# A change to a kernel

A Trainium2 kernel in raw Bass. Each change is traced through the code before it is run; then its result is given, and at the end why.

## The inputs

The reference program's inputs, by name, type and shape:

~~~text
x: float32 [2, 256, 128]
ctx_1024: float32 [2, 512, 128]
mask_1x1xSxS2_ik1: int32 [1, 1, 256, 512]
L0_attn_Wq: float32 [128, 1024]
L0_attn_bq: float32 [1024]
L0_attn_Wk: float32 [128, 1024]
L0_attn_bk: float32 [1024]
L0_attn_Wv: float32 [128, 1024]
L0_attn_bv: float32 [1024]
L0_attn_Wo: float32 [1024, 128]
L0_attn_bo: float32 [128]
L0_xattn_Wq: float32 [128, 128]
L0_xattn_bq: float32 [128]
L0_xattn_Wk: float32 [128, 128]
L0_xattn_bk: float32 [128]
L0_xattn_Wv: float32 [128, 128]
L0_xattn_bv: float32 [128]
L0_xattn_Wo: float32 [128, 128]
L0_xattn_bo: float32 [128]
L0_ffn_gate_w: float32 [128, 8]
L0_ffn_w_gate: float32 [8, 128, 256]
L0_ffn_w_up: float32 [8, 128, 256]
L0_ffn_w_down: float32 [8, 256, 128]
L0_ffn_ws_gate: float32 [128, 256]
L0_ffn_ws_up: float32 [128, 256]
L0_ffn_ws_down: float32 [256, 128]
~~~

## The kernel

This version passes the check below.

~~~python
from contextlib import ExitStack
import concourse.bass as bass
from concourse import mybir
F32 = mybir.dt.float32
BF16 = mybir.dt.bfloat16
ALU = mybir.AluOpType
ACT = mybir.ActivationFunctionType
AX = mybir.AxisListType
P = 128
B, S, D = 2, 256, 128
C = S // P
NC_ = B * C
T = B * S
H1, HD1 = 16, 64
NP = H1 // 2
H2, HD2 = 16, 8
SK = 512
KC = SK // P
TK = B * SK
PARTS = 3
KSTACK = PARTS * PARTS * HD2
HG = 4
NG = H2 // HG
CW = P // HG
NE, FF = 8, 256
FC = FF // P
EPS = 1e-5
MASKED = 1e30
BANK = 512
SCALE1 = 1.0 / 8.0
SCALE2 = float(HD2) ** -0.5
PT_SLOTS = 6
PT_BANK, O_BANK, MID_BANK = 4, 6, 7
N_SELF = B * NP
N_CROSS = B * H2
LAG_T, LAG_V = 2, 3
LAST_G = N_SELF + N_CROSS + LAG_V + 1
BETWEEN = {
    11: [("wo", 0, 0), ("wo", 0, 1), ("residual", 0, 0)],
    12: [("x_hat", 0, 0), ("turn", 0, 0), ("turned", 0, 0)],
    13: [("q", 0, 0), ("parts", 0, 0)],
    N_SELF + 3: [("wo", 1, 0)],
    N_SELF + 4: [("wo", 1, 1)],
    N_SELF + 5: [("residual", 1, 0)],
    N_SELF + 6: [("x_hat", 1, 0)],
    N_SELF + 7: [("turn", 1, 0)],
    N_SELF + 8: [("turned", 1, 0)],
    N_SELF + 9: [("q", 1, 0)],
    N_SELF + 10: [("parts", 1, 0)],
    N_SELF + 22: [("wo2", 0, 0)],
    N_SELF + 23: [("residual2", 0, 0)],
    N_SELF + 24: [("x_hat2", 0, 0)],
    N_SELF + 25: [("turn2", 0, 0)],
    N_SELF + 26: [("turned2", 0, 0)],
    N_SELF + 27: [("gate", 0, 0)],
    N_SELF + 28: [("shift", 0, 0)],
    N_SELF + 29: [("gate_exp", 0, 0)],
}
N_FFN = B * (NE + 1)
FFN_BETWEEN = {
    0: [("wo2", 1, 0), ("residual2", 1, 0)],
    1: [("x_hat2", 1, 0), ("weights", 0, 0)],
    2: [("turn2", 1, 0), ("turned2", 1, 0)],
    3: [("gate", 1, 0)],
    4: [("shift", 1, 0), ("gate_exp", 1, 0)],
    6: [("weights", 1, 0)],
}
def items():
    out = [("ctx_t", 0, "act"), ("ctx_t", 1, "act"), ("kx", 0, "act"), ("kx", 1, "act"),
           ("vx", 0, "act"), ("vx", 1, "act"), ("x_t", 0, "act")]
    for p in range(NP):
        out += [("q", p, "act"), ("k", p, "dve")]
    return out
ITEMS = items()
V_BANKS = (4, 5, 6, 7)
V_ITEMS = {g: [(c, half) for c in (2 * g, 2 * g + 1) for half in (0, 1)] for g in range(NC_ // 2)}
def evacuated(j):
    engine = ITEMS[j][2]
    return engine, sum(1 for x in ITEMS[:j + 1] if x[2] == engine)
def index_of(kind, which):
    return [x[:2] for x in ITEMS].index((kind, which))
def build(nc, a, out):
    with ExitStack() as ctx:
        def sb(name, shape, dt=F32):
            return ctx.enter_context(nc.sbuf_tensor(name, shape, dt))
        def sem(name):
            return ctx.enter_context(nc.semaphore(name))
        ps = ctx.enter_context(nc.psum_tensor("ps", [P, 8, BANK], F32))
        ident = sb("ident", [P, P])
        x_in = sb("x_in", [P, NC_, D])
        x_bo = sb("x_bo", [P, NC_, D])
        x1 = sb("x1", [P, NC_, D])
        x1_bo = x_bo
        x2 = x_in
        bo1 = sb("bo1", [P, D])
        bo2 = sb("bo2", [P, D])
        stats = sb("stats", [P, NC_, 6])
        mean_var = sb("mean_var", [P, NC_, 2])
        var_eps = sb("var_eps", [P, NC_])
        minus_half = sb("minus_half", [P, NC_])
        rstd = sb("rstd", [P, NC_])
        x_hat = sb("x_hat", [P, NC_, D])
        x_hat_t = sb("x_hat_t", [P, T])
        w_in1 = sb("w_in1", [P, 3, H1 * HD1])
        wq1, wk1, wv1 = (w_in1[:, i, :] for i in range(3))
        wo1 = sb("wo1", [P, NP, D])
        biases = sb("biases", [P, 3 * NP + 2])
        bias1 = biases[:, 0:3 * NP].rearrange("p (i n) -> p i n", i=3)
        bias2 = biases[:, 3 * NP:3 * NP + 2]
        bq1_s = sb("bq1_s", [P, NP])
        q1_t = sb("q1_t", [P, NP, T])
        k1_t = sb("k1_t", [P, NP, T])
        v1 = sb("v1", [P, NC_, H1 * HD1])
        o1_t = sb("o1_t", [P, NP, T])
        low1 = sb("low1", [P, 2, 2, C])
        sum1 = sb("sum1", [P, 2, 2, C])
        rec1 = sb("rec1", [P, 2, 2, C])
        prob1 = sb("prob1", [P, 3, 2, C * S])
        prob1_t = sb("prob1_t", [P, 2, 2, C * S])
        prob1_flat = prob1[:, :, :, :].rearrange("p a r n -> p (a r n)")
        prob1_t_flat = prob1_t[:, :, :, :].rearrange("p a r n -> p (a r n)")
        k2_parts = prob1_flat[:, 0:PARTS * TK // 2].bitcast(BF16).rearrange("p (j t) -> p j t", j=PARTS)
        mask_in = prob1_t_flat[:, 0:C * SK].bitcast(mybir.dt.int32).rearrange("p (c k) -> p c k", c=C)
        ctx_in = prob1_t_flat[:, C * SK:C * SK + B * KC * D].rearrange("p (c d) -> p c d", d=D)
        context = sb("context", [P, 3, TK])
        ctx_t, k2_t, k2_rest = (context[:, i, :] for i in range(3))
        wq2 = sb("wq2", [P, D])
        wk2 = sb("wk2", [P, D])
        wv2 = sb("wv2", [P, D])
        wo2 = sb("wo2", [P, NG, D])
        bv2 = sb("bv2", [P, NG])
        mask_add = sb("mask_add", [P, C, SK])
        q2_t = sb("q2_t", [P, S])
        q2_rest = sb("q2_rest", [P, S])
        q2_parts = sb("q2_parts", [P, PARTS, S], BF16)
        k2_stack = sb("k2_stack", [KSTACK, H2, TK], BF16)
        q2_stack = sb("q2_stack", [KSTACK, H2, T], BF16)
        v2 = sb("v2", [P, B * KC, H2, CW])
        low2 = sb("low2", [P, 2, C])
        sum2 = sb("sum2", [P, 2, C, HG])
        rec2 = sb("rec2", [P, 2, C, HG])
        rec2_wide = sb("rec2_wide", [P, 2, C, P])
        o_rec = sb("o_rec", [P, 2, S])
        def attn_tile(t, i):
            return t[:, 2 * i:2 * i + 2, :].rearrange("p a n -> p (a n)")
        score2 = [attn_tile(q1_t, i).rearrange("p (c k) -> p c k", c=C) for i in (0, 1)]
        prob2 = [attn_tile(*x).rearrange("p (c k) -> p c k", c=C) for x in ((q1_t, 2), (q1_t, 3), (k1_t, 0))]
        prob2_t = [attn_tile(k1_t, 1)]
        prob2_t += [prob1_flat[:, i * KC * S:(i + 1) * KC * S] for i in range(3)]
        prob2_t += [prob1_t_flat[:, i * KC * S:(i + 1) * KC * S] for i in range(2)]
        prob2_t = [x.rearrange("p (k t) -> p k t", t=S) for x in prob2_t]
        o2_t = k1_t[:, 4:8, :]
        gate_w = sb("gate_w", [P, NE])
        wg, wu = (t[:, :, :].rearrange("p a n -> p (a n)")[:, 0:(NE + 1) * FF].rearrange("p (e f) -> p e f", f=FF)
                  for t in (w_in1, context))
        wd = v1[:, :, :].rearrange("p c n -> p (c n)")[:, 0:(NE + 1) * FC * D]\
            .rearrange("p (e f n) -> p e f n", e=NE + 1, f=FC)
        silu = [q1_t[:, i, :] for i in (0, 1)]
        hid = [q1_t[:, i, :].rearrange("p (f t) -> p f t", f=FC) for i in (2, 3)]
        y_part = [k1_t[:, 2 + i, 0:C * D].rearrange("p (c n) -> p c n", c=C) for i in (0, 1)]
        acc = k1_t[:, 0, :].rearrange("p (c n) -> p c n", c=NC_)
        y_out = k1_t[:, 1, :].rearrange("p (c n) -> p c n", c=NC_)
        rank = sb("rank", [P, NC_, NE])
        logit = sb("logit", [P, NC_, NE])
        gate_e = sb("gate_e", [P, NC_, NE])
        gate_s = sb("gate_s", [P, NC_, NE])
        pick = sb("pick", [P, NC_, NE])
        pick1 = sb("pick1", [P, NC_, NE])
        pick2 = sb("pick2", [P, NC_, NE])
        rest = sb("rest", [P, NC_, NE])
        w_e = sb("w_e", [P, NC_, NE])
        col = sb("col", [P, 6, NC_])
        k2_dram = nc.dram_tensor("k2_dram", [PARTS, D, TK], BF16, kind="Internal").ap()
        q2_dram = nc.dram_tensor("q2_dram", [B, PARTS, D, S], BF16, kind="Internal").ap()
        d_x, d_ctx, d_wk2, d_wv2, d_wq2 = map(sem, ("d_x", "d_ctx", "d_wk2", "d_wv2", "d_wq2"))
        d_wq1, d_wk1, d_wv1, d_wo1 = map(sem, ("d_wq1", "d_wk1", "d_wv1", "d_wo1"))
        d_bias, d_mask, d_bo, d_pad, d_ffn, d_wd = map(sem, ("d_bias", "d_mask", "d_bo", "d_pad", "d_ffn", "d_wd"))
        d_kdram, d_kstack, d_out = map(sem, ("d_kdram", "d_kstack", "d_out"))
        d_qdram = [sem(f"d_qdram{b}") for b in range(B)]
        d_qstack = [sem(f"d_qstack{b}") for b in range(B)]
        s_pad0, s_const, s_ident = map(sem, ("s_pad0", "s_const", "s_ident"))
        s_dve, s_pool = map(sem, ("s_dve", "s_pool"))
        s_v = sem("s_v")
        s_vev = {0: sem("s_vev_act"), 1: sem("s_vev_dve")}
        s_item = sem("s_item")
        s_ev = {"act": sem("s_ev_act"), "dve": sem("s_ev_dve")}
        s_bq = sem("s_bq")
        s_var, s_rstd, s_xhat, s_xhat_ps, s_xhat_t = map(sem, ("s_var", "s_rstd", "s_xhat", "s_xhat_ps", "s_xhat_t"))
        s_kparts, s_qparts, s_maskadd = map(sem, ("s_kparts", "s_qparts", "s_maskadd"))
        s_xbo, s_x1, s_x1bo, s_x2 = map(sem, ("s_xbo", "s_x1", "s_x1bo", "s_x2"))
        s_score1, s_low1, s_exp1, s_rec1, s_norm1 = map(sem, ("s_score1", "s_low1", "s_exp1", "s_rec1", "s_norm1"))
        s_turn1, s_pt1, s_pv1, s_o1 = map(sem, ("s_turn1", "s_pt1", "s_pv1", "s_o1"))
        s_wo, s_q2ps = map(sem, ("s_wo", "s_q2ps"))
        s_wide2 = sem("s_wide2")
        s_score2, s_low2, s_exp2, s_rec2 = map(sem, ("s_score2", "s_low2", "s_exp2", "s_rec2"))
        s_turn2a, s_turn2b, s_pt2a, s_pt2b = map(sem, ("s_turn2a", "s_turn2b", "s_pt2a", "s_pt2b"))
        s_orec_ps, s_orec, s_o2 = map(sem, ("s_orec_ps", "s_orec", "s_o2"))
        s_logit, s_lshift, s_gexp, s_we = map(sem, ("s_logit", "s_lshift", "s_gexp", "s_we"))
        s_g, s_u, s_silu, s_hid, s_y, s_ypart, s_acc = map(sem, (
            "s_g", "s_u", "s_silu", "s_hid", "s_y", "s_ypart", "s_acc"))
        def chunks(ap):
            return ap.rearrange("b (c p) d -> p (b c) d", p=P)
        block = ctx.enter_context(nc.Block())
        @block.sync
        def _(sp):
            def load(dst, src, s):
                sp.dma_start(dst, src).then_inc(s, 16)
            load(x_in[:, :, :], chunks(a["x"]), d_x)
            load(ctx_in, chunks(a["ctx_1024"]), d_ctx)
            load(wk2[:, :], a["L0_xattn_Wk"], d_wk2)
            load(wq1, a["L0_attn_Wq"], d_wq1)
            load(wk1, a["L0_attn_Wk"], d_wk1)
            load(wv2[:, :], a["L0_xattn_Wv"], d_wv2)
            load(wv1, a["L0_attn_Wv"], d_wv1)
            load(mask_in, a["mask_1x1xSxS2_ik1"].rearrange("a b (c p) k -> p (a b c) k", p=P), d_mask)
            load(wq2[:, :], a["L0_xattn_Wq"], d_wq2)
            load(wo1[:, :, :], a["L0_attn_Wo"].rearrange("(p r) n -> r p n", r=P), d_wo1)
            sp.wait_ge(s_kparts, 1)
            load(k2_dram.rearrange("j r t -> r j t"), k2_parts, d_kdram)
            sp.wait_ge(d_kdram, 16)
            for j in range(PARTS):
                for i in range(PARTS):
                    r = (j * PARTS + i) * HD2
                    load(k2_stack[r:r + HD2, :, :], k2_dram[j].rearrange("(d h) t -> d h t", d=HD2), d_kstack)
            sp.wait_ge(s_v, NC_ * 2)
            load(wg[:, 0:NE, :], a["L0_ffn_w_gate"].rearrange("e d f -> d e f"), d_ffn)
            load(wu[:, 0:NE, :], a["L0_ffn_w_up"].rearrange("e d f -> d e f"), d_ffn)
            load(wg[:, NE, :], a["L0_ffn_ws_gate"], d_ffn)
            load(wu[:, NE, :], a["L0_ffn_ws_up"], d_ffn)
            load(gate_w[:, :], a["L0_ffn_gate_w"], d_ffn)
            for b in range(B):
                sp.wait_ge(s_qparts, b + 1)
                load(q2_dram[b].rearrange("i r t -> r i t"), q2_parts[:, :, :], d_qdram[b])
                sp.wait_ge(d_qdram[b], 16)
                for j in range(PARTS):
                    r = j * PARTS * HD2
                    load(q2_stack[r:r + PARTS * HD2, :, b * S:(b + 1) * S],
                         q2_dram[b].rearrange("i (d h) t -> (i d) h t", d=HD2), d_qstack[b])
                if b == 0:
                    sp.wait_ge(s_pv1, N_SELF)
                    load(wd[:, 0:NE, :, :], a["L0_ffn_w_down"].rearrange("e (f r) n -> r e f n", r=P), d_wd)
                    load(wd[:, NE, :, :], a["L0_ffn_ws_down"].rearrange("(f r) n -> r f n", r=P), d_wd)
            out_c = chunks(out)
            for b in range(B):
                sp.wait_ge(s_ypart, (b + 1) * (NE + 1))
                load(out_c[:, b * C:(b + 1) * C, :], y_out[:, b * C:(b + 1) * C, :], d_out)
            sp.wait_ge(d_out, 16 * B)
        @block.gpsimd
        def _(pool):
            chain = [0]
            def link(ins):
                chain[0] += 1
                ins.then_inc(s_pool, 1)
                pool.wait_ge(s_pool, chain[0])
            link(nc.gpsimd.memset(ident[:, :], 0.0))
            nc.gpsimd.affine_select(out=ident[:, :], in_=ident[:, :], compare_op=ALU.not_equal, fill=1.0,
                                    base=0, pattern=[[-1, P]], channel_multiplier=1).then_inc(s_ident, 1)
            link(nc.gpsimd.memset(minus_half[:, :], -0.5))
            def reciprocal_std(k, first, count):
                pool.wait_ge(s_var, k + 1)
                link(nc.gpsimd.tensor_scalar(var_eps[:, first:first + count], mean_var[:, first:first + count, 1],
                                             EPS, None, ALU.add))
                nc.gpsimd.tensor_tensor(rstd[:, first:first + count], var_eps[:, first:first + count],
                                        minus_half[:, first:first + count], ALU.pow).then_inc(s_rstd, 1)
            reciprocal_std(0, 0, NC_)
            nc.gpsimd.memset(wo2[:, :, :], 0.0).then_inc(s_pad0, 1)
            nc.gpsimd.memset(bv2[:, :], 0.0).then_inc(s_pad0, 1)
            nc.gpsimd.memset(v2[:, :, :, :], 0.0).then_inc(s_const, 1)
            for e in range(NE):
                nc.gpsimd.memset(rank[:, :, e], float(NE - e)).then_inc(s_const, 1)
            pool.dma_start(bo1[:, :], a["L0_attn_bo"].rearrange("(o n) -> o n", o=1).to_broadcast([P, D])).then_inc(d_bo, 16)
            pool.dma_start(bo2[:, :], a["L0_xattn_bo"].rearrange("(o n) -> o n", o=1).to_broadcast([P, D])).then_inc(d_bo, 16)
            pool.wait_ge(s_pad0, 2)
            for g in range(HG):
                rows = slice(CW * g, CW * g + HD2)
                pool.dma_start(wo2[rows, :, :], a["L0_xattn_Wo"].rearrange("(k g d) n -> g d k n", g=HG, d=HD2)[g]
                               ).then_inc(d_pad, 16)
                pool.dma_start(bv2[rows, :], a["L0_xattn_bv"][g]
                               ).then_inc(d_pad, 16)
            pool.wait_ge(d_x, 16)
            pool.wait_ge(d_bo, 32)
            for c in range(NC_):
                nc.gpsimd.tensor_tensor(x_bo[:, c, :], x_in[:, c, :], bo1[:, :], ALU.add).then_inc(s_xbo, 1)
            def add_bo2(b):
                pool.wait_ge(s_x1, b + 1)
                for c in range(b * C, (b + 1) * C):
                    nc.gpsimd.tensor_tensor(x1_bo[:, c, :], x1[:, c, :], bo2[:, :], ALU.add).then_inc(s_x1bo, 1)
            def divide1(s):
                for r in range(2):
                    pool.wait_ge(s_rec1, 2 * s + r + 1)
                    pr = prob1[:, s % 3, r, :].rearrange("p (c i) -> p c i", c=C)
                    nc.gpsimd.tensor_tensor(pr, pr, rec1[:, s % 2, r, :].unsqueeze(2).to_broadcast([P, C, S]),
                                            ALU.mult).then_inc(s_norm1, 1)
            def widen(k):
                pool.wait_ge(s_rec2, k + 1)
                if k >= 2:
                    pool.wait_ge(s_orec_ps, k - 1)
                nc.gpsimd.tensor_copy(rec2_wide[:, k % 2, :, :].rearrange("p c (g d) -> p c g d", g=HG),
                                      rec2[:, k % 2, :, :].unsqueeze(3).to_broadcast([P, C, HG, CW])
                                      ).then_inc(s_wide2, 1)
            def divide2(k):
                b, hg = divmod(k, NG)
                pool.wait_ge(s_orec, k + 1)
                o = o2_t[:, hg, b * S:(b + 1) * S]
                link(nc.gpsimd.tensor_tensor(o, o_rec[:, 0, :], o_rec[:, 1, :], ALU.mult))
                nc.gpsimd.tensor_scalar(o, o, bv2[:, hg:hg + 1], None, ALU.add).then_inc(s_o2, 1)
            pool.wait_ge(d_pad, 32 * HG)
            for g in range(LAST_G + 2):
                n = g - N_SELF
                if n >= HG and n % HG == 0 and n <= N_CROSS:
                    widen(n // HG - 1)
                if 1 <= g <= N_SELF:
                    divide1(g - 1)
                for kind, b, _ in BETWEEN.get(g, ()):
                    if kind == "residual":
                        reciprocal_std(1 + b, b * C, C)
                        add_bo2(b)
                    elif kind == "residual2":
                        reciprocal_std(3 + b, b * C, C)
                if n >= 2 * HG and n % HG == 0 and n <= N_CROSS + HG:
                    divide2(n // HG - 2)
            reciprocal_std(4, C, C)
            for i in range(N_FFN):
                b, k = divmod(i, NE + 1)
                if 1 <= k < NE:
                    pool.wait_ge(s_ypart, i + 1)
                    if k > 1:
                        pool.wait_ge(s_acc, b * (NE - 1) + k - 1)
                    sums = acc[:, b * C:(b + 1) * C, :]
                    nc.gpsimd.tensor_tensor(sums, sums, y_part[k % 2], ALU.add).then_inc(s_acc, 1)
        @block.scalar
        def _(act):
            act.dma_start(biases[:, :], a["biases"]).then_inc(d_bias, 16)
            act.wait_ge(d_bias, 16)
            nc.scalar.mul(bq1_s[:, :], bias1[:, 0, :], -SCALE1).then_inc(s_bq, 1)
            def evacuate(j, kind, which):
                act.wait_ge(s_item, j + 1)
                bank = ps[:, j % 8, :]
                if kind == "ctx_t":
                    ins = nc.scalar.copy(ctx_t[:, which * BANK:(which + 1) * BANK], bank)
                elif kind == "kx":
                    ins = nc.scalar.activation(k2_t[:, which * BANK:(which + 1) * BANK], bank, ACT.Identity,
                                               bias=bias2[:, 1:2])
                elif kind == "vx":
                    if which == 0:
                        act.wait_ge(s_const, 1 + NE)
                    ins = nc.scalar.copy(v2[:, which * KC:(which + 1) * KC, :, 0:HD2],
                                         bank.rearrange("p (c h d) -> p c h d", c=KC, h=H2))
                elif kind == "x_t":
                    ins = nc.scalar.copy(x_hat_t[:, :], bank)
                elif kind == "q":
                    if which == 0:
                        act.wait_ge(s_bq, 1)
                    ins = nc.scalar.activation(q1_t[:, which, :], bank, ACT.Identity,
                                               bias=bq1_s[:, which:which + 1], scale=-SCALE1)
                ins.then_inc(s_ev["act"], 1)
            for j, (kind, which, engine) in enumerate(ITEMS):
                if engine == "act":
                    evacuate(j, kind, which)
            def x_hat_evac(k, b):
                act.wait_ge(s_xhat_ps, k)
                nc.scalar.copy(x_hat_t[:, b * S:(b + 1) * S], ps[:, MID_BANK, 0:S]).then_inc(s_xhat_t, 1)
            act.wait_ge(d_kdram, 16)
            def between(what):
                kind, b, _ = what
                if kind == "turned":
                    x_hat_evac(1 + b, b)
                elif kind == "turned2":
                    x_hat_evac(3 + b, b)
                elif kind == "gate_exp":
                    act.wait_ge(s_lshift, b + 1)
                    nc.scalar.activation(gate_e[:, b * C:(b + 1) * C, :], logit[:, b * C:(b + 1) * C, :], ACT.Exp
                                         ).then_inc(s_gexp, 1)
            def exp1(s):
                for r in range(2):
                    act.wait_ge(s_low1, 2 * s + r + 1)
                    if s >= 2:
                        act.wait_ge(s_rec1, 2 * (s - 2) + r + 1)
                    if s >= 3:
                        act.wait_ge(s_turn1, 2 * (s - 3) + r + 1)
                    for c in range(C):
                        e = nc.scalar.activation(prob1[:, s % 3, r, c * S:(c + 1) * S],
                                                 ps[:, 2 * (s % 2) + r, c * S:(c + 1) * S], ACT.Exp,
                                                 bias=low1[:, s % 2, r, c:c + 1], scale=-1.0,
                                                 accum_out=sum1[:, s % 2, r, c:c + 1])
                    e.then_inc(s_exp1, 1)
            def exp2(n):
                for c in range(C):
                    act.wait_ge(s_low2, C * n + c + 1)
                    if n >= 3 and c == 0:
                        act.wait_ge(s_turn2b, n - 2)
                    if n % HG == 0 and c == 0 and n >= 2 * HG:
                        act.wait_ge(s_rec2, n // HG - 1)
                    nc.scalar.activation(prob2[n % 3][:, c, :], score2[n % 2][:, c, :], ACT.Exp,
                                         bias=low2[:, n % 2, c:c + 1], scale=-1.0,
                                         accum_out=sum2[:, n // HG % 2, c, n % HG:n % HG + 1]
                                         ).then_inc(s_exp2, 1)
            for g in range(LAST_G + 2):
                n = g - N_SELF
                for i, (c, half) in enumerate(V_ITEMS.get(g, ())):
                    if half == 0:
                        act.wait_ge(s_v, len(V_BANKS) * g + i + 1)
                        nc.scalar.copy(v1[:, c, 0:BANK], ps[:, V_BANKS[i], :]).then_inc(s_vev[0], 1)
                for what in BETWEEN.get(g, ()):
                    between(what)
                if g < N_SELF:
                    exp1(g)
                if 0 <= n < N_CROSS:
                    exp2(n)
                if 0 <= g - LAG_V < N_SELF:
                    b, p = divmod(g - LAG_V, NP)
                    act.wait_ge(s_pv1, g - LAG_V + 1)
                    nc.scalar.activation(o1_t[:, p, b * S:(b + 1) * S], ps[:, O_BANK, 0:S], ACT.Identity,
                                         bias=bias1[:, 2, p:p + 1]).then_inc(s_o1, 1)
                if 0 <= n - LAG_T < N_CROSS:
                    act.wait_ge(s_turn2b, n - LAG_T + 1)
                    nc.scalar.copy(prob2_t[(n - LAG_T) % PT_SLOTS][:, 2:4, :],
                                   ps[:, PT_BANK + 1, :].rearrange("p (k t) -> p k t", k=2)).then_inc(s_pt2b, 1)
                if n >= 2 * HG and n % HG == 0:
                    k = n // HG - 2
                    act.wait_ge(s_orec_ps, k + 1)
                    if k >= 1:
                        act.wait_ge(s_o2, k)
                    nc.scalar.copy(o_rec[:, :, :], ps[:, O_BANK, :].rearrange("p (a t) -> p a t", a=2)
                                   ).then_inc(s_orec, 1)
            for i in range(N_FFN):
                act.wait_ge(s_g, i + 1)
                if i >= 2:
                    act.wait_ge(s_hid, i - 1)
                nc.scalar.activation(silu[i % 2], ps[:, i % 2, :], ACT.Silu).then_inc(s_silu, 1)
                for what in FFN_BETWEEN.get(i, ()):
                    between(what)
        @block.tensor
        def _(pe):
            mm, turn = nc.tensor.matmul, nc.tensor.transpose
            pe.wait_ge(s_ident, 1)
            for j, (kind, which, _) in enumerate(ITEMS):
                bank = ps[:, j % 8, :]
                if j >= 8:
                    engine, value = evacuated(j - 8)
                    pe.wait_ge(s_ev[engine], value)
                if kind == "ctx_t":
                    if which == 0:
                        pe.wait_ge(d_ctx, 16)
                    for c in range(KC):
                        last = turn(bank[:, c * P:(c + 1) * P], ctx_in[:, which * KC + c, :], ident[:, :])
                elif kind == "kx":
                    if which == 0:
                        pe.wait_ge(d_wk2, 16)
                        pe.wait_ge(s_ev["act"], 2)
                    last = mm(bank, wk2[:, :], ctx_t[:, which * BANK:(which + 1) * BANK], start=True, stop=True)
                elif kind == "vx":
                    if which == 0:
                        pe.wait_ge(d_wv2, 16)
                    for c in range(KC):
                        t = (which * KC + c) * P
                        last = mm(bank[:, c * P:(c + 1) * P], ctx_t[:, t:t + P], wv2[:, :], start=True, stop=True)
                elif kind == "x_t":
                    pe.wait_ge(s_xhat, 1)
                    for c in range(NC_):
                        last = turn(bank[:, c * P:(c + 1) * P], x_hat[:, c, :], ident[:, :])
                else:
                    if which == 0:
                        pe.wait_ge(d_wq1 if kind == "q" else d_wk1, 16)
                    if kind == "q" and which == 0:
                        pe.wait_ge(s_ev["act"], evacuated(index_of("x_t", 0))[1])
                    w = wq1 if kind == "q" else wk1
                    last = mm(bank, w[:, which * P:(which + 1) * P], x_hat_t[:, :], start=True, stop=True)
                last.then_inc(s_item, 1)
            def out_proj1(b, c):
                if b == 0:
                    pe.wait_ge(d_wo1, 16)
                pe.wait_ge(s_o1, NP * (b + 1))
                t = b * S + c * P
                for p in range(NP):
                    last = mm(ps[:, MID_BANK, c * P:(c + 1) * P], o1_t[:, p, t:t + P], wo1[:, p, :],
                              start=p == 0, stop=p == NP - 1)
                if c == C - 1:
                    last.then_inc(s_wo, 1)
            def out_proj2(b):
                if b == 0:
                    pe.wait_ge(d_pad, 32 * HG)
                else:
                    pe.wait_ge(s_lshift, 1)
                pe.wait_ge(s_o2, NG * (b + 1))
                for c in range(C):
                    t = b * S + c * P
                    for hg in range(NG):
                        last = mm(ps[:, MID_BANK, c * P:(c + 1) * P], o2_t[:, hg, t:t + P], wo2[:, hg, :],
                                  start=hg == 0, stop=hg == NG - 1)
                last.then_inc(s_wo, 1)
            def turn_x_hat(k, b):
                pe.wait_ge(s_xhat, k + 1)
                for c in range(C):
                    last = turn(ps[:, MID_BANK, c * P:(c + 1) * P], x_hat[:, b * C + c, :], ident[:, :])
                last.then_inc(s_xhat_ps, 1)
            def query2(b):
                if b == 0:
                    pe.wait_ge(d_wq2, 16)
                pe.wait_ge(s_xhat_t, b + 1)
                mm(ps[:, MID_BANK, S:2 * S], wq2[:, :], x_hat_t[:, b * S:(b + 1) * S],
                   start=True, stop=True).then_inc(s_q2ps, 1)
            def gate(b):
                if b == 0:
                    pe.wait_ge(d_ffn, 16 * 5)
                pe.wait_ge(s_xhat_t, 3 + b)
                for c in range(C):
                    t = b * S + c * P
                    last = mm(ps[:, MID_BANK, S + c * NE:S + (c + 1) * NE], x_hat_t[:, t:t + P], gate_w[:, :],
                              start=True, stop=True)
                last.then_inc(s_logit, 1)
            def between(what):
                kind, b, c = what
                if kind == "wo":
                    out_proj1(b, c)
                elif kind == "turn":
                    turn_x_hat(1 + b, b)
                elif kind == "q":
                    query2(b)
                elif kind == "wo2":
                    out_proj2(b)
                elif kind == "turn2":
                    turn_x_hat(3 + b, b)
                elif kind == "gate":
                    gate(b)
            def scores1(s):
                b, p = divmod(s, NP)
                for r in range(2):
                    if s >= 2:
                        pe.wait_ge(s_exp1, 2 * (s - 2) + r + 1)
                    rows = slice(HD1 * r, HD1 * (r + 1))
                    for c in range(C):
                        last = mm(ps[:, 2 * (s % 2) + r, c * S:(c + 1) * S],
                                  q1_t[rows, p, b * S + c * P:b * S + (c + 1) * P],
                                  k1_t[rows, p, b * S:(b + 1) * S], start=True, stop=True)
                    last.then_inc(s_score1, 1)
            def values1(s):
                b, p = divmod(s, NP)
                pe.wait_ge(s_pt1, 2 * (s + 1))
                if s >= 1:
                    pe.wait_ge(s_o1, s)
                for c in range(C):
                    for r in range(2):
                        h = 2 * p + r
                        last = mm(ps[HD1 * r:HD1 * (r + 1), O_BANK, 0:S],
                                  v1[:, b * C + c, h * HD1:(h + 1) * HD1],
                                  prob1_t[:, s % 2, r, c * S:(c + 1) * S], start=c == 0, stop=c == C - 1)
                last.then_inc(s_pv1, 1)
            def turn1(s):
                for r in range(2):
                    pe.wait_ge(s_norm1, 2 * s + r + 1)
                    if s >= 1:
                        pe.wait_ge(s_pt1, 2 * (s - 1) + r + 1)
                    else:
                        pe.wait_ge(s_vev[r], NC_)
                    for c in range(C):
                        for i in range(C):
                            last = turn(ps[:, PT_BANK + r, i * S + c * P:i * S + (c + 1) * P],
                                        prob1[:, s % 3, r, c * S + i * P:c * S + (i + 1) * P], ident[:, :])
                    last.then_inc(s_turn1, 1)
            def scores2(n):
                b, h = divmod(n, H2)
                if n == 0:
                    pe.wait_ge(d_kstack, 16 * PARTS * PARTS)
                if h == 0:
                    pe.wait_ge(d_qstack[b], 16 * PARTS)
                for c in range(C):
                    if n >= 2:
                        pe.wait_ge(s_low2, C * (n - 2) + c + 1)
                    else:
                        pe.wait_ge(s_exp1, 2 * (N_SELF - 2 + n) + c + 1)
                    t = b * S + c * P
                    mm(ps[:, 2 * (n % 2) + c, :], q2_stack[:, h, t:t + P],
                       k2_stack[:, h, b * SK:(b + 1) * SK], start=True, stop=True).then_inc(s_score2, 1)
            def values2(k, half):
                b, hg = divmod(k, NG)
                if half == 0:
                    pe.wait_ge(s_pt2a, HG * (k + 1))
                    pe.wait_ge(s_pt2b, HG * (k + 1))
                    if k >= 1:
                        pe.wait_ge(s_orec, k)
                    else:
                        pe.wait_ge(s_o1, N_SELF)
                for kc in (2 * half, 2 * half + 1):
                    for g in range(HG):
                        mm(ps[CW * g:CW * (g + 1), O_BANK, 0:S], v2[:, b * KC + kc, HG * hg + g, :],
                           prob2_t[(HG * k + g) % PT_SLOTS][:, kc, :], start=kc == 0, stop=kc == KC - 1)
                if half == 1:
                    pe.wait_ge(s_wide2, k + 1)
                    for c in range(C):
                        last = turn(ps[:, O_BANK, S + c * P:S + (c + 1) * P], rec2_wide[:, k % 2, c, :], ident[:, :])
                    last.then_inc(s_orec_ps, 1)
            def turn2(n):
                pe.wait_ge(s_exp2, C * (n + 1))
                for half, done, free in ((0, s_turn2a, s_pt2a), (1, s_turn2b, s_pt2b)):
                    if n >= 1:
                        pe.wait_ge(free, n)
                    else:
                        pe.wait_ge(s_pt1, 2 * N_SELF)
                    for k2 in range(2):
                        kc = 2 * half + k2
                        for c in range(C):
                            last = turn(ps[:, PT_BANK + half, k2 * S + c * P:k2 * S + (c + 1) * P],
                                        prob2[n % 3][:, c, kc * P:(kc + 1) * P], ident[:, :])
                    last.then_inc(done, 1)
            def values_of_tokens(g):
                for i, (c, half) in enumerate(V_ITEMS[g]):
                    if g == 0:
                        if i == 0:
                            pe.wait_ge(d_wv1, 16)
                    else:
                        pe.wait_ge(s_vev[half], 2 * (g - 1) + i // 2 + 1)
                    mm(ps[:, V_BANKS[i], :], x_hat_t[:, c * P:(c + 1) * P],
                       wv1[:, half * BANK:(half + 1) * BANK], start=True, stop=True).then_inc(s_v, 1)
            pe.wait_ge(s_ev["act"], evacuated(index_of("q", NP - 1))[1])
            pe.wait_ge(s_ev["dve"], evacuated(index_of("k", NP - 1))[1])
            for g in range(LAST_G + 1):
                n = g - N_SELF
                if g < N_SELF:
                    scores1(g)
                if 0 <= n < N_CROSS:
                    scores2(n)
                if g in V_ITEMS:
                    values_of_tokens(g)
                for what in BETWEEN.get(g, ()):
                    between(what)
                if 0 <= g - LAG_V < N_SELF:
                    values1(g - LAG_V)
                if n >= HG + LAG_V:
                    k, half = divmod(n - LAG_V, HG)
                    if half < 2 and 1 <= k <= B * NG:
                        values2(k - 1, half)
                if 0 <= g - LAG_T < N_SELF:
                    turn1(g - LAG_T)
                if 0 <= n - LAG_T < N_CROSS:
                    turn2(n - LAG_T)
            pe.wait_ge(s_low2, C * N_CROSS)
            pe.wait_ge(s_pt2a, N_CROSS)
            pe.wait_ge(s_pt2b, N_CROSS)
            for i in range(N_FFN + 1):
                if i < N_FFN:
                    b, k = divmod(i, NE + 1)
                    e, rows = (k - 1) % (NE + 1), slice(b * S, (b + 1) * S)
                    if i >= 2:
                        pe.wait_ge(s_silu, i - 1)
                    for f in range(FC):
                        last = mm(ps[:, i % 2, f * S:(f + 1) * S], wg[:, e, f * P:(f + 1) * P], x_hat_t[:, rows],
                                  start=True, stop=True)
                    last.then_inc(s_g, 1)
                    if i >= 2:
                        pe.wait_ge(s_hid, i - 1)
                    for f in range(FC):
                        last = mm(ps[:, 2 + i % 2, f * S:(f + 1) * S], wu[:, e, f * P:(f + 1) * P], x_hat_t[:, rows],
                                  start=True, stop=True)
                    last.then_inc(s_u, 1)
                if i >= 1:
                    e = ((i - 1) % (NE + 1) - 1) % (NE + 1)
                    if i == 1:
                        pe.wait_ge(d_wd, 32)
                    pe.wait_ge(s_hid, i)
                    if i >= 3:
                        pe.wait_ge(s_ypart, i - 2)
                    for c in range(C):
                        for f in range(FC):
                            last = mm(ps[:, 4 + (i - 1) % 2, c * P:(c + 1) * P],
                                      hid[(i - 1) % 2][:, f, c * P:(c + 1) * P], wd[:, e, f, :],
                                      start=f == 0, stop=f == FC - 1)
                    last.then_inc(s_y, 1)
                for what in FFN_BETWEEN.get(i, ()):
                    between(what)
        @block.vector
        def _(dve):
            chain = [0]
            def link(ins):
                chain[0] += 1
                ins.then_inc(s_dve, 1)
                dve.wait_ge(s_dve, chain[0])
            def statistics(k, src, first, count):
                for c in range(first, first + count):
                    ins = nc.vector.bn_stats(stats[:, c, :], src[:, c, :])
                link(ins)
                for c in range(first, first + count):
                    ins = nc.vector.bn_aggr(mean_var[:, c, :], stats[:, c, :])
                ins.then_inc(s_var, 1)
            def normalise(k, src, first, count):
                dve.wait_ge(s_var, k + 1)
                dve.wait_ge(s_rstd, k + 1)
                for c in range(first, first + count):
                    ins = nc.vector.tensor_scalar(x_hat[:, c, :], src[:, c, :], mean_var[:, c, 0:1],
                                                  rstd[:, c:c + 1], ALU.subtract, ALU.mult)
                ins.then_inc(s_xhat, 1)
            dve.wait_ge(d_x, 16)
            statistics(0, x_in, 0, NC_)
            normalise(0, x_in, 0, NC_)
            def split(full, rest_, parts):
                link(nc.vector.tensor_copy(parts[:, 0, :], full))
                link(nc.vector.tensor_tensor(rest_, full, parts[:, 0, :], ALU.subtract))
                link(nc.vector.tensor_copy(parts[:, 1, :], rest_))
                return nc.vector.tensor_tensor(parts[:, 2, :], rest_, parts[:, 1, :], ALU.subtract)
            dve.wait_ge(d_bias, 16)
            for j, (kind, which, engine) in enumerate(ITEMS):
                if engine != "dve":
                    continue
                dve.wait_ge(s_item, j + 1)
                bank = ps[:, j % 8, :]
                ins = nc.vector.tensor_scalar(k1_t[:, which, :], bank, bias1[:, 1, which:which + 1], None, ALU.add)
                ins.then_inc(s_ev["dve"], 1)
                if (kind, which) == ("k", 1):
                    dve.wait_ge(s_ev["act"], evacuated(index_of("kx", 1))[1])
                    split(k2_t, k2_rest, k2_parts).then_inc(s_kparts, 1)
                if (kind, which) == ("k", 4):
                    dve.wait_ge(d_mask, 16)
                    nc.vector.tensor_scalar(mask_add[:, :, :], mask_in, 0, MASKED, ALU.is_equal, ALU.mult
                                            ).then_inc(s_maskadd, 1)
            def residual(k, b, dst, src, done):
                dve.wait_ge(s_wo, k + 1)
                ins = nc.vector.tensor_tensor(dst[:, b * C:(b + 1) * C, :],
                                              ps[:, MID_BANK, 0:C * P].rearrange("p (c n) -> p c n", c=C),
                                              src[:, b * C:(b + 1) * C, :], ALU.add)
                ins.then_inc(done, 1)
                dve.wait_ge(done, b + 1)
            def between(what):
                kind, b, c = what
                if kind == "residual":
                    dve.wait_ge(s_xbo, C * (b + 1))
                    residual(b, b, x1, x_bo, s_x1)
                    statistics(1 + b, x1, b * C, C)
                elif kind == "x_hat":
                    normalise(1 + b, x1, b * C, C)
                elif kind == "parts":
                    dve.wait_ge(s_q2ps, b + 1)
                    if b >= 1:
                        dve.wait_ge(d_qdram[b - 1], 16)
                    link(nc.vector.tensor_scalar(q2_t[:, :], ps[:, MID_BANK, S:2 * S], bias2[:, 0:1], -SCALE2,
                                                 ALU.add, ALU.mult))
                    split(q2_t[:, :], q2_rest[:, :], q2_parts).then_inc(s_qparts, 1)
                elif kind == "residual2":
                    dve.wait_ge(s_x1bo, C * (b + 1))
                    residual(2 + b, b, x2, x1_bo, s_x2)
                    statistics(3 + b, x2, b * C, C)
                elif kind == "x_hat2":
                    normalise(3 + b, x2, b * C, C)
                elif kind == "shift":
                    shift_logits(b)
                elif kind == "weights":
                    gate_weights(b)
            v = nc.vector
            def rows_of(b):
                return slice(b * C, (b + 1) * C)
            def wide(i, b):
                return col[:, i, rows_of(b)].unsqueeze(2).to_broadcast([P, C, NE])
            def shift_logits(b):
                cs = rows_of(b)
                dve.wait_ge(s_logit, b + 1)
                link(v.tensor_copy(logit[:, cs, :],
                                   ps[:, MID_BANK, S:S + C * NE].rearrange("p (c e) -> p c e", c=C)))
                link(v.tensor_reduce(col[:, 0, cs], logit[:, cs, :], AX.X, ALU.max))
                v.tensor_tensor(logit[:, cs, :], logit[:, cs, :], wide(0, b), ALU.subtract).then_inc(s_lshift, 1)
            def gate_weights(b):
                cs = rows_of(b)
                dve.wait_ge(s_gexp, b + 1)
                link(v.tensor_reduce(col[:, 1, cs], gate_e[:, cs, :], AX.X, ALU.add))
                link(v.reciprocal(col[:, 2, cs], col[:, 1, cs]))
                link(v.tensor_tensor(gate_s[:, cs, :], gate_e[:, cs, :], wide(2, b), ALU.mult))
                def first_largest(values, to):
                    link(v.tensor_reduce(col[:, 3, cs], values, AX.X, ALU.max))
                    link(v.tensor_tensor(pick[:, cs, :], values, wide(3, b), ALU.is_equal))
                    link(v.tensor_tensor(pick[:, cs, :], pick[:, cs, :], rank[:, cs, :], ALU.mult))
                    link(v.tensor_reduce(col[:, 4, cs], pick[:, cs, :], AX.X, ALU.max))
                    link(v.tensor_tensor(to, pick[:, cs, :], wide(4, b), ALU.is_equal))
                first_largest(gate_s[:, cs, :], pick1[:, cs, :])
                link(v.scalar_tensor_tensor(out=rest[:, cs, :], in0=pick1[:, cs, :], scalar=-2.0,
                                            in1=gate_s[:, cs, :], op0=ALU.mult, op1=ALU.add))
                first_largest(rest[:, cs, :], pick2[:, cs, :])
                link(v.tensor_tensor(pick[:, cs, :], pick1[:, cs, :], pick2[:, cs, :], ALU.add))
                link(v.tensor_tensor(pick[:, cs, :], pick[:, cs, :], gate_s[:, cs, :], ALU.mult))
                link(v.tensor_reduce(col[:, 5, cs], pick[:, cs, :], AX.X, ALU.add))
                link(v.tensor_scalar(col[:, 5, cs], col[:, 5, cs], 1e-20, None, ALU.add))
                link(v.reciprocal(col[:, 0, cs], col[:, 5, cs]))
                link(v.tensor_tensor(w_e[:, cs, :], pick[:, cs, :], wide(0, b), ALU.mult))
            def low_scores1(s):
                for r in range(2):
                    dve.wait_ge(s_score1, 2 * s + r + 1)
                    nc.vector.tensor_reduce(low1[:, s % 2, r, :],
                                            ps[:, 2 * (s % 2) + r, :].rearrange("p (c i) -> p c i", c=C),
                                            AX.X, ALU.min).then_inc(s_low1, 1)
            def low_scores2(n):
                for c in range(C):
                    dve.wait_ge(s_score2, C * n + c + 1)
                    if n >= 2:
                        dve.wait_ge(s_exp2, C * (n - 2) + c + 1)
                    nc.vector.tensor_tensor_reduce(out=score2[n % 2][:, c, :], in0=ps[:, 2 * (n % 2) + c, :],
                                                   in1=mask_add[:, c, :], scale=1.0, scalar=3e38,
                                                   op0=ALU.add, op1=ALU.min, accum_out=low2[:, n % 2, c:c + 1]
                                                   ).then_inc(s_low2, 1)
            dve.wait_ge(s_maskadd, 1)
            dve.wait_ge(s_const, 1 + NE)
            for g in range(LAST_G + 1):
                n = g - N_SELF
                for i, (c, half) in enumerate(V_ITEMS.get(g, ())):
                    if half == 1:
                        dve.wait_ge(s_v, len(V_BANKS) * g + i + 1)
                        nc.vector.tensor_copy(v1[:, c, BANK:2 * BANK], ps[:, V_BANKS[i], :]).then_inc(s_vev[1], 1)
                if g < N_SELF:
                    low_scores1(g)
                if 0 <= n < N_CROSS:
                    low_scores2(n)
                for what in BETWEEN.get(g, ()):
                    between(what)
                if 1 <= g <= N_SELF:
                    for r in range(2):
                        dve.wait_ge(s_exp1, 2 * (g - 1) + r + 1)
                        nc.vector.reciprocal(rec1[:, (g - 1) % 2, r, :], sum1[:, (g - 1) % 2, r, :]
                                             ).then_inc(s_rec1, 1)
                if n >= HG and n % HG == 0 and n <= N_CROSS:
                    k = n // HG - 1
                    dve.wait_ge(s_exp2, C * n)
                    nc.vector.reciprocal(rec2[:, k % 2, :, :], sum2[:, k % 2, :, :]).then_inc(s_rec2, 1)
                if 0 <= g - LAG_T < N_SELF:
                    for r in range(2):
                        dve.wait_ge(s_turn1, 2 * (g - LAG_T) + r + 1)
                        nc.vector.tensor_copy(prob1_t[:, g % 2, r, :], ps[:, PT_BANK + r, :]).then_inc(s_pt1, 1)
                if 0 <= n - LAG_T < N_CROSS:
                    dve.wait_ge(s_turn2a, n - LAG_T + 1)
                    nc.vector.tensor_copy(prob2_t[(n - LAG_T) % PT_SLOTS][:, 0:2, :],
                                          ps[:, PT_BANK, :].rearrange("p (k t) -> p k t", k=2)).then_inc(s_pt2a, 1)
            def bank_y(i):
                return ps[:, 4 + i % 2, 0:C * D].rearrange("p (c n) -> p c n", c=C)
            def outputs(i):
                b, k = divmod(i, NE + 1)
                cs = rows_of(b)
                dve.wait_ge(s_y, i + 1)
                if k == 0:
                    v.tensor_tensor(acc[:, cs, :], bank_y(i), x2[:, cs, :], ALU.add).then_inc(s_ypart, 1)
                elif k < NE:
                    if k >= 3:
                        dve.wait_ge(s_acc, b * (NE - 1) + k - 2)
                    v.tensor_tensor(y_part[k % 2], bank_y(i), w_e[:, cs, k - 1:k].to_broadcast([P, C, D]),
                                    ALU.mult).then_inc(s_ypart, 1)
                else:
                    dve.wait_ge(s_acc, (b + 1) * (NE - 1))
                    for c in range(C):
                        ins = v.scalar_tensor_tensor(out=y_out[:, b * C + c, :], in0=bank_y(i)[:, c, :],
                                                     scalar=w_e[:, b * C + c, k - 1:k], in1=acc[:, b * C + c, :],
                                                     op0=ALU.mult, op1=ALU.add)
                    ins.then_inc(s_ypart, 1)
            for i in range(N_FFN + 1):
                if i < N_FFN:
                    dve.wait_ge(s_silu, i + 1)
                    dve.wait_ge(s_u, i + 1)
                    if i >= 2:
                        dve.wait_ge(s_y, i - 1)
                    v.tensor_tensor(hid[i % 2], silu[i % 2].rearrange("p (f t) -> p f t", f=FC),
                                    ps[:, 2 + i % 2, :].rearrange("p (f t) -> p f t", f=FC), ALU.mult
                                    ).then_inc(s_hid, 1)
                if i >= 1:
                    outputs(i - 1)
                for what in FFN_BETWEEN.get(i, ()):
                    between(what)
INPUTS = ["x", "ctx_1024", "mask_1x1xSxS2_ik1", "biases"]
INPUTS += ["L0_attn_" + w for w in ("Wq", "Wk", "Wv", "Wo", "bo")]
INPUTS += ["L0_xattn_" + w for w in ("Wq", "Wk", "Wv", "Wo", "bv", "bo")]
INPUTS += ["L0_ffn_" + w for w in ("gate_w", "w_gate", "w_up", "w_down", "ws_gate", "ws_up", "ws_down")]
def kernel(**inputs):
    import numpy as np
    import concourse.bacc as bacc
    from concourse.bass_utils import run_bass_kernel_spmd
    nc = bacc.Bacc("TRN2", target_bir_lowering=False, num_devices=1)
    laid = dict(inputs)
    columns = [np.asarray(inputs["L0_attn_" + w]).reshape(NP, P).T for w in ("bq", "bk", "bv")]
    columns += [np.asarray(inputs["L0_xattn_" + w]).reshape(H2, HD2).T.reshape(P, 1) for w in ("bq", "bk")]
    for w in ("L0_xattn_Wq", "L0_xattn_Wk"):
        laid[w] = np.asarray(inputs[w]).reshape(D, H2, HD2).transpose(0, 2, 1).reshape(D, D)
    laid["biases"] = np.concatenate(columns, axis=1)
    laid["L0_xattn_bv"] = np.asarray(inputs["L0_xattn_bv"]).reshape(NG, HG, HD2).transpose(1, 2, 0)
    arrays, aps = {}, {}
    for name in INPUTS:
        array = np.ascontiguousarray(laid[name])
        arrays[f"in_{name}"] = array
        aps[name] = nc.dram_tensor(f"in_{name}", array.shape, mybir.dt.from_np(array.dtype), kind="ExternalInput").ap()
    out = nc.dram_tensor("out", (B, S, D), F32, kind="ExternalOutput").ap()
    build(nc, aps, out)
    return run_bass_kernel_spmd(nc, [arrays], core_ids=[0]).results[0]["out"]
~~~

## The check

Each version is built for the chip and then run in the instruction-level simulator with its race detector on. The run must end, and the outputs must be finite and agree with the reference within bounds. A version can fail by a data race, a semaphore race, a deadlock, NaN or inf, wrong values, a read of memory that it has not written, or a refusal by the build. The simulator fills memory that was never written with NaN and refuses most reads of bytes that still belong to an earlier tile. The race detector takes semaphore waits and drains, with what follows from them, as order. Queue order serves between TensorE's matmuls and transposes, except in the row-tile case below; on another engine it does not order a compute instruction's write after an earlier compute instruction's read, whatever the distance. It also counts as data races, when nothing orders them, two engines on one PSUM bank and 32-partition quadrant, reads included; two matmuls from different row tiles of one tiling mode into one bank and quadrant; and two Pool instructions in which different Q7 cores both read or both write the same 16 partitions, the cores being counted from each operand's start partition. A wait on an engine's compute instruction covers its earlier compute instructions. Most reads of SBUF or PSUM bytes last written under another tensor's name are refused, padding included.

## Change 1, to the kernel above

~~~diff
--- before.py
+++ after.py
@@ -34,7 +34,7 @@
 N_SELF = B * NP
 N_CROSS = B * H2
 LAG_T, LAG_V = 2, 3
-LAST_G = N_SELF + N_CROSS + LAG_V + 1
+LAST_G = N_SELF + N_CROSS + LAG_V + 2
 BETWEEN = {
     11: [("wo", 0, 0), ("wo", 0, 1), ("residual", 0, 0)],
     12: [("x_hat", 0, 0), ("turn", 0, 0), ("turned", 0, 0)],
@@ -47,14 +47,14 @@
     N_SELF + 8: [("turned", 1, 0)],
     N_SELF + 9: [("q", 1, 0)],
     N_SELF + 10: [("parts", 1, 0)],
-    N_SELF + 22: [("wo2", 0, 0)],
-    N_SELF + 23: [("residual2", 0, 0)],
-    N_SELF + 24: [("x_hat2", 0, 0)],
-    N_SELF + 25: [("turn2", 0, 0)],
-    N_SELF + 26: [("turned2", 0, 0)],
-    N_SELF + 27: [("gate", 0, 0)],
-    N_SELF + 28: [("shift", 0, 0)],
-    N_SELF + 29: [("gate_exp", 0, 0)],
+    N_SELF + 25: [("wo2", 0, 0)],
+    N_SELF + 26: [("residual2", 0, 0)],
+    N_SELF + 27: [("x_hat2", 0, 0)],
+    N_SELF + 28: [("turn2", 0, 0)],
+    N_SELF + 29: [("turned2", 0, 0)],
+    N_SELF + 30: [("gate", 0, 0)],
+    N_SELF + 31: [("shift", 0, 0)],
+    N_SELF + 32: [("gate_exp", 0, 0)],
 }
 N_FFN = B * (NE + 1)
 FFN_BETWEEN = {
@@ -72,7 +72,7 @@
         out += [("q", p, "act"), ("k", p, "dve")]
     return out
 ITEMS = items()
-V_BANKS = (4, 5, 6, 7)
+V_BANKS = (7, 4, 5, 6)
 V_ITEMS = {g: [(c, half) for c in (2 * g, 2 * g + 1) for half in (0, 1)] for g in range(NC_ // 2)}
 def evacuated(j):
     engine = ITEMS[j][2]
@@ -551,8 +551,9 @@
                     pe.wait_ge(s_norm1, 2 * s + r + 1)
                     if s >= 1:
                         pe.wait_ge(s_pt1, 2 * (s - 1) + r + 1)
-                    else:
-                        pe.wait_ge(s_vev[r], NC_)
+                    elif r == 0:
+                        pe.wait_ge(s_vev[0], NC_)
+                        pe.wait_ge(s_vev[1], NC_)
                     for c in range(C):
                         for i in range(C):
                             last = turn(ps[:, PT_BANK + r, i * S + c * P:i * S + (c + 1) * P],
@@ -608,19 +609,21 @@
                     if g == 0:
                         if i == 0:
                             pe.wait_ge(d_wv1, 16)
+                        engine, value = evacuated(max(j for j in range(len(ITEMS)) if j % 8 == V_BANKS[i]))
+                        pe.wait_ge(s_ev[engine], value)
                     else:
                         pe.wait_ge(s_vev[half], 2 * (g - 1) + i // 2 + 1)
                     mm(ps[:, V_BANKS[i], :], x_hat_t[:, c * P:(c + 1) * P],
                        wv1[:, half * BANK:(half + 1) * BANK], start=True, stop=True).then_inc(s_v, 1)
-            pe.wait_ge(s_ev["act"], evacuated(index_of("q", NP - 1))[1])
-            pe.wait_ge(s_ev["dve"], evacuated(index_of("k", NP - 1))[1])
             for g in range(LAST_G + 1):
                 n = g - N_SELF
+                if g == 0:
+                    values_of_tokens(0)
                 if g < N_SELF:
                     scores1(g)
                 if 0 <= n < N_CROSS:
                     scores2(n)
-                if g in V_ITEMS:
+                if g >= 1 and g in V_ITEMS:
                     values_of_tokens(g)
                 for what in BETWEEN.get(g, ()):
                     between(what)
@@ -797,6 +800,11 @@
             dve.wait_ge(s_const, 1 + NE)
             for g in range(LAST_G + 1):
                 n = g - N_SELF
+                if 1 <= g <= N_SELF:
+                    for r in range(2):
+                        dve.wait_ge(s_exp1, 2 * (g - 1) + r + 1)
+                        nc.vector.reciprocal(rec1[:, (g - 1) % 2, r, :], sum1[:, (g - 1) % 2, r, :]
+                                             ).then_inc(s_rec1, 1)
                 for i, (c, half) in enumerate(V_ITEMS.get(g, ())):
                     if half == 1:
                         dve.wait_ge(s_v, len(V_BANKS) * g + i + 1)
@@ -807,11 +815,6 @@
                     low_scores2(n)
                 for what in BETWEEN.get(g, ()):
                     between(what)
-                if 1 <= g <= N_SELF:
-                    for r in range(2):
-                        dve.wait_ge(s_exp1, 2 * (g - 1) + r + 1)
-                        nc.vector.reciprocal(rec1[:, (g - 1) % 2, r, :], sum1[:, (g - 1) % 2, r, :]
-                                             ).then_inc(s_rec1, 1)
                 if n >= HG and n % HG == 0 and n <= N_CROSS:
                     k = n // HG - 1
                     dve.wait_ge(s_exp2, C * n)
~~~

### Trace

1. Hunks in the diff's order:
 - `LAST_G` goes from 52 to 53, a trip bound on PE, DVE, ACT and Pool.
 - The eight second-block steps in `BETWEEN` for b=0 move from n=22..29 to n=25..32. They touch MID_BANK 7, x2, x_hat, x_hat_t and logit.
 - `V_BANKS` becomes (7,4,5,6).
 - `turn1(0)` waits for both `s_vev` semaphores at r=0.
 - `values_of_tokens(0)` gains waits on `s_ev` per bank.
 - The two waits for all of q and k before PE's loop are removed, and `values_of_tokens(0)` runs ahead of `scores1(0)`.
 - DVE's rec1 reciprocal moves to the top of each trip.

2. Trip bound. PE and DVE now run n up to 37, ACT and Pool up to 38.
 - ACT's `n >= 2*HG and n % HG == 0` has no upper limit. Its values are 8..36, and 40 is not reached, so k ends at 7.
 - `values2` ends at n=35 and 36 (k=8, halves 0 and 1); n=37 gives half 2 and is skipped.
 - Pool's last `divide2` is n=36.
 - The copies guarded by `n - LAG_T < N_CROSS` end at n=33. The extra trip is empty.

3. The `s_ev` waits. ITEMS has 23 entries: 0..6 are ACT items, q_p is 7+2p (ACT too) and k_p is 8+2p. The last user of each V bank:
 - bank 7: item 15 (q4), act, value 12
 - bank 4: item 20 (k6), dve, value 7
 - bank 5: item 21 (q7), act, value 15
 - bank 6: item 22 (k7), dve, value 8

 Each matmul therefore waits for the reader of its bank. The first one also reads x_hat_t, written at act value 7, which 12 covers. wv1 is guarded by `pe.wait_ge(d_wv1, 16)`.

4. Removed waits: act 15 and dve 8. Does `scores1(0)` still have q1_t and k1_t, and banks 0 and 1 free? It now follows `values_of_tokens(0)` on PE, whose third and fourth matmuls wait for act 15 and dve 8, exactly the removed values. Banks 0..3 were last used by items 16..19, which those totals include. The ITEMS loop itself never relied on the removed lines.

5. New V banks. Items i=0,2 (half 0) use banks 7 and 5 and are copied by ACT; i=1,3 (half 1) use banks 4 and 6 and are copied by DVE.
 - At g=1 the waits are `2 * (g - 1) + i // 2 + 1`, so 1,1,2,2 on the semaphore of the same half. Bank 7 waits for ACT's first copy, bank 4 for DVE's first, bank 5 for ACT's second, bank 6 for DVE's second. All match.
 - ACT and DVE take the s_v values 4g+i+1 and still index `V_BANKS[i]`, so they read what PE wrote.

6. Next users of those banks. Bank 4 is last read by DVE and bank 5 by ACT, the reverse of before. `turn1(0)` at g=2 writes bank 4 with r=0 and bank 5 with r=1. It waits for s_vev[0] ≥ 4 and s_vev[1] ≥ 4 at r=0, before either write, so the reversal is covered. `values1(0)` at g=3 writes bank 6 and reads both halves of v1; the same PE waits cover both. MID_BANK 7 is first written at g=11, later still.

7. Can the new order at g=0 deadlock? PE issues V(0) and then scores1(0). ACT copies V items with s_v 1 and 3 and then runs exp1(0); DVE copies with s_v 2 and 4 and then runs low_scores1(0). Both consume in PE's order. Before its loop DVE waits only for s_maskadd and s_const, and ACT for d_kdram; none depends on V. SP's `sp.wait_ge(s_v, NC_ * 2)` needs 8, reached only after V(1), when all wq1, wk1 and wv1 reads precede on PE. The overwrite of w_in1 stays ordered.

8. Reciprocal at the top. At trip g DVE now waits for exp1(g-1) before low_scores1(g). exp1(g-1) needs low1(g-1), rec1(g-3) and turn1(g-4), all issued in earlier trips.
 - g=1: exp1(0) needs low_scores1(0), done at g=0. ACT's V(1) copies come after it.
 - g=12: exp1(11) sits in ACT's trip 11 with no BETWEEN wait ahead of it.
 - g=13: exp1(12) follows "turned", which needs PE's turn at g=12 and DVE's x_hat at g=12, before the new wait.
 - g=16: exp1(15) is ACT's trip 15; scores2 waits 29..32 of s_exp1 are unaffected.

 No cycle appears.

9. Does the earlier write of rec1 race with Pool? rec1[(g-1)%2] was last read by divide1(g-3). At the end of trip g-1 DVE waited for turn1(g-3), for both r, which PE issues after s_norm1 of that s. The chain Pool, PE, DVE orders the write after the read and needs nothing from trip g. sum1 is read after its own s_exp1 wait, and exp1(g+1) waits for s_rec1 of g-1. The later low_scores1 now has more order behind it, not less.

10. BETWEEN moves. "wo2" at n=25 waits s_o2 ≥ 4: Pool's divide2(3) is at n=20, fed by ACT's orec and PE's values2 at n=20. s_wo reaches 3, as residual(2) expects.
 - n=26: DVE residual2 and statistics(3); Pool reciprocal_std(3) in the same trip.
 - n=27: normalise needs s_rstd 4.
 - n=28: PE turn needs s_xhat 4, and then values2 half 1, which needs widen(5) from Pool's n=24.
 - n=29: ACT needs s_xhat_ps 3.
 - n=30: gate needs s_xhat_t 3.
 - n=31: shift needs s_logit 1.
 - n=32: gate_exp needs s_lshift 1.

 Every producer is in an earlier trip, or the same trip for Pool. Pool's block at n=26 stands between divide2 and widen trips 24 and 28, and DVE's n=26 does not need Pool.

11. Bank 7 through that stretch: residual2's DVE read precedes s_xhat, which PE's turn waits for; ACT's read precedes s_xhat_t, which gate waits for; DVE's logit read precedes s_lshift, which wo2 for b=1 waits for. No two engines share the bank unordered. The Trainium skill's PSUM page states that two engines on one bank and quadrant collide even at different addresses, and each handover here has a semaphore.

12. FFN boundary. PE's i=0 reads x_hat_t of b=0, waited for at gate. "weights" b=0 waits s_gexp 1, set in ACT's n=32, before ACT's FFN loop. x_hat_t of b=1 is rewritten only through FFN_BETWEEN. FFN writes into q1_t and k1_t keep the tail waits on s_low2, s_pt2a and s_pt2b.

13. Weighing. No fault was found. The riskiest new access is turn1(0) writing banks 4 and 5, whose readers swapped engines; `pe.wait_ge(s_vev[1], NC_)` at r=0 together with the s_vev[0] wait closes it. Second is scores1(0) without its old waits, closed by the per-bank waits reaching act 15 and dve 8. The forecast is that the version passes.

Verdict before the run: it passes the check (chance of passing: 95 in 100).

### Result

The version passed the check.

## Why change 1 passed

A near version failed with a data race:

~~~text
PsumBankConflict: PSUM bank conflict (core 0): PE WRITE(ps) and the earlier DVE READ(ps) both use PSUM bank 4, partitions 0-31, and nothing orders them: the earlier instruction is DVE instruction #32 and engine PE is only synchronized with DVE instructions through #30.
Prior Instruction I-2339 : DVE TensorCopy wait:S[s_v]>=6 out=[dt.float32@v1_set+2560:[[4096, 128], [1, 512]]] in=[dt.float32@ps_set+2048:[[4096, 128], [1, 512]]]  update:S[s_vev_dve]++1
[cut]
~~~

From that version to this one:

~~~diff
--- before.py
+++ after.py
@@ -552,6 +552,7 @@
                     if s >= 1:
                         pe.wait_ge(s_pt1, 2 * (s - 1) + r + 1)
-                    else:
-                        pe.wait_ge(s_vev[r], NC_)
+                    elif r == 0:
+                        pe.wait_ge(s_vev[0], NC_)
+                        pe.wait_ge(s_vev[1], NC_)
                     for c in range(C):
                         for i in range(C):
~~~

The easiest place to break was `turn1(0)`. With `V_BANKS = (7, 4, 5, 6)`, the half-1 item i=1 lands in bank 4, so DVE reads bank 4 last and ACT reads bank 5; in the passing kernel ACT read bank 4 and DVE bank 5.

The old `pe.wait_ge(s_vev[r], NC_)` paired bank `PT_BANK + r` with the reader of that half, and that protected the passing kernel. After the rotation, r=0 would take its `s_vev` wait only on ACT before writing bank 4. Its `s_norm1` wait reaches DVE only through the r=0 reciprocal of trip g=1, which this change moves ahead of the V copies of that trip, so it does not cover the copy either. The new `elif r == 0:` takes both `pe.wait_ge(s_vev[0], NC_)` and `pe.wait_ge(s_vev[1], NC_)` before either bank is written.

The near version kept the old line. Its message names a DVE TensorCopy with `S[s_v]>=6`, source `ps_set+2048` and destination `v1_set+2560`: g=1, i=1, bank 2048/512 = 4, c=2 (2·1024+512). PE was synchronised only through DVE #30, and the copy is #32. Counted in the code, #30 is the r=0 reciprocal of trip g=1, which PE reaches through `s_norm1`. The PE instruction is cut from the message; in the code the next PE write to bank 4 after that copy is the r=0 transpose of `turn1(0)`.

The rule is that two engines may not use one PSUM bank and quadrant unordered; it comes from the message and the Trainium skill's PSUM page. On the chip: not run.

The trace in hindsight. The forecast was right. Step 6 decided it: it found the swapped readers of banks 4 and 5 and closed them with both waits at r=0, the place where the near version failed.

Four steps overstate, without harm. Step 7, "Before its loop DVE waits only for s_maskadd and s_const, and ACT for d_kdram": both engines also wait earlier, for instance on `s_item` and `d_bias`; none of those needs V(0). Step 12, x_hat_t of b=1 "is rewritten only through FFN_BETWEEN": `("turned", 1, 0)` at `N_SELF + 8` rewrites it too, before the FFN. Step 6, values1(0) "reads both halves of v1": with p=0 it reads only columns 0 to 127, all in half 0; half 1 is read from p=4 on. Step 10, "DVE's n=26 does not need Pool": `residual2` waits for `s_x1bo`, which Pool raises in `add_bo2`, though many trips earlier.

The pass supports the removed-wait, moved-reciprocal and moved-BETWEEN checks in steps 4 and 8 to 11 as far as the simulator goes.

To carry over. When PSUM banks are reassigned among items that different engines evacuate, recheck each next writer of a bank: its waits must cover, directly or through a chain, the last read by the engine that now evacuates that bank, before the first write.
